# A change to a kernel

A Trainium2 kernel in raw Bass. Each change is traced through the code before it is run; then its result is given, and at the end why.

## The inputs

The reference program's inputs, by name, type and shape:

~~~text
x: float32 [16, 128, 512]
ctx_2048: float32 [16, 128, 512]
L0_xattn_Wq: float32 [512, 128]
L0_xattn_Wkv: float32 [1024, 128]
L0_xattn_Wout: float32 [128, 512]
L0_xattn_bout: float32 [128]
L0_ffn_w_gate: float32 [2048, 512]
L0_ffn_w_up: float32 [2048, 512]
L0_ffn_w_down: float32 [512, 2048]
L1_xattn_Wq: float32 [128, 128]
L1_xattn_bq: float32 [128]
L1_xattn_Wk: float32 [128, 128]
L1_xattn_bk: float32 [128]
L1_xattn_Wv: float32 [128, 128]
L1_xattn_bv: float32 [128]
L1_xattn_Wo: float32 [128, 128]
L1_xattn_bo: float32 [128]
L1_ffn_gate_weight: float32 [32, 512]
L1_ffn_gate_up_proj: float32 [32, 384, 512]
L1_ffn_down_proj: float32 [32, 512, 192]
L1_ffn_similarity: float32 [32, 32]
~~~

## The kernel

This version passes the check below. Parts that the changes do not touch are left out, as marked.

~~~python
import concourse.bass as bass
from concourse import mybir
from contextlib import ExitStack
F32 = mybir.dt.float32
F16 = mybir.dt.float16
BF16 = mybir.dt.bfloat16
U32 = mybir.dt.uint32
I32 = mybir.dt.int32
ACT = mybir.ActivationFunctionType
ALU = mybir.AluOpType
AX = mybir.AxisListType
P = 128
B, S, D = 16, 128, 512
KD = D // P
H = 8
DH0 = 64
DH1 = 16
FF = 2048
NC_ = FF // P
E, TOPK, SEL = 32, 8, 4
# ... lines 21 to 26 stand in the diff
MAGIC = 12582912.0
WS = 64.0
HS = 2.0 ** -10
def block_products(nc, out, pairs, start, stop):
    for n, (a, b) in enumerate(pairs):
        last = nc.tensor.matmul(out, a, b, start=start and n == 0, stop=stop and n == len(pairs) - 1)
    return last
def layer_norm_scales(nc, tag, stats, mv, rstd):
    with ExitStack() as ctx:
        veps = ctx.enter_context(nc.sbuf_tensor(tag + "veps", [P, B], F32))
        root = ctx.enter_context(nc.sbuf_tensor(tag + "root", [P, B], F32))
        t = ctx.enter_context(nc.sbuf_tensor(tag + "newton", [P, B], F32))
        step = ctx.enter_context(nc.semaphore(tag + "ln_step"))
        rooted = ctx.enter_context(nc.semaphore(tag + "ln_rooted"))
        block = ctx.enter_context(nc.Block())
        @block.vector
        def _(dve):
            for b in range(B):
                dve.bn_aggr(mv[:, b, :], stats[:, b, :]).then_inc(step, 1)
            dve.wait_ge(step, B)
            dve.tensor_scalar(veps[:, :], mv[:, :, 1], LN_EPS, None, ALU.add).then_inc(step, 1)
            dve.wait_ge(rooted, 1)
            dve.reciprocal(rstd[:, :], root[:, :]).then_inc(step, 1)
            dve.wait_ge(step, B + 2)
            dve.tensor_tensor(t[:, :], rstd[:, :], rstd[:, :], ALU.mult).then_inc(step, 1)
# ... lines 52 to 54 left out
            dve.tensor_scalar(t[:, :], t[:, :], -0.5, 1.5, ALU.mult, ALU.add).then_inc(step, 1)
            dve.wait_ge(step, B + 5)
            dve.tensor_tensor(rstd[:, :], rstd[:, :], t[:, :], ALU.mult).then_inc(step, 1)
        @block.scalar
        def _(act):
            act.wait_ge(step, B + 1)
            act.activation(root[:, :], veps[:, :], ACT.Sqrt).then_inc(rooted, 1)
def split_weights(nc, tag, items):
    with ExitStack() as ctx:
        loaded = ctx.enter_context(nc.semaphore(tag + "w_loaded"))
        scaled = ctx.enter_context(nc.semaphore(tag + "w_scaled"))
        high = ctx.enter_context(nc.semaphore(tag + "w_high"))
        block = ctx.enter_context(nc.Block())
        @block.sync
        def _(sp):
            for src, raw, _, _ in items:
                sp.dma_start(raw, src).then_inc(loaded, 16)
            sp.wait_ge(loaded, 16 * len(items))
        @block.gpsimd
        def _(pool):
            pool.wait_ge(loaded, 16 * len(items))
            for _, raw, _, _ in items:
                pool.tensor_scalar(raw, raw, WS, None, ALU.mult).then_inc(scaled, 1)
        @block.scalar
        def _(act):
            for n, (_, raw, hi, _) in enumerate(items):
                act.wait_ge(scaled, n + 1)
                act.activation(hi, raw, ACT.Copy).then_inc(high, 1)
        @block.vector
        def _(dve):
            for n, (_, raw, hi, lo) in enumerate(items):
                dve.wait_ge(high, n + 1)
                dve.tensor_tensor(lo, raw, hi, ALU.subtract)
# ... lines 88 to 90 left out
        def _(pool):
            nc.clear_and_free_semaphores(semaphores)
def dynamic(t, i):
    if isinstance(i, int):
        return t[:, i, :]
    return t[:, bass.ds(i, 1), :].rearrange("p a n -> p (a n)")
def need(eng, sem, count):
    if not isinstance(count, int) or count > 0:
        eng.wait_ge(sem, count)
# ... lines 100 to 113 left out
def attention(nc, layer, x_all, stats, mv, rstd, d):
# ... lines 115 to 123 left out
    MR = 64 if L0 else 96
# ... lines 125 to 129 left out
    with ExitStack() as ctx:
        sb = lambda n, s, t: ctx.enter_context(nc.sbuf_tensor(f"a{layer}_{n}", s, t))
        sem = lambda n: semaphores.append(nc.alloc_semaphore(name=f"a{layer}_{n}")) or semaphores[-1]
        ps = lambda n, s: ctx.enter_context(nc.psum_tensor(f"a{layer}_{n}", s, F32))
        if L0:
# ... lines 135 to 138 left out
            with nc.sbuf_tensor("a0_wraw", [P, 3, H * DH0], F32) as raw:
# ... lines 140 to 145 left out
        else:
# ... lines 147 to 153 left out
            with nc.sbuf_tensor("a1_wraw", [P, 5, P], F32) as raw:
# ... lines 155 to 172 left out
        sums = sb("sums", [P, 2, D], F32)
# ... lines 174 to 186 left out
        block = ctx.enter_context(nc.Block())
# ... lines 188 to 254 left out
            def turn(batch):
                n2, n1 = after(batch, 0, 2 * H)[0], after(batch, 0, H)[0]
                if exists(n2):
                    need(sp, inputs_split, n2[0])
                    load_context(n2[0])
                if exists(n1):
                    stack(n1)
# ... lines 262 to 649 left out
        sb = lambda n, s, t: ctx.enter_context(nc.sbuf_tensor("qw_" + n, s, t))
        sem = lambda n: ctx.enter_context(nc.semaphore("qw_" + n))
        raw = sb("raw", [P, 3, N], F32)
        part = sb("part", [P, 3, P], F32)
# ... lines 654 to 657 left out
        loaded, step, one_set, summed = [sem(f"loaded{n}") for n in range(3)], sem("step"), sem("one_set"), sem("summed")
        block = ctx.enter_context(nc.Block())
        @block.sync
        def _(sp):
            for n, name in enumerate(("wgT", "wuT", "wdT")):
                sp.dma_start(raw[:, n, :].rearrange("p (k n) -> p k n", k=N // d[name].shape[1]),
                             d[name].rearrange("(k p) n -> p k n", p=P)).then_inc(loaded[n], 16)
            for n in range(3):
                sp.wait_ge(loaded[n], 16)
        @block.gpsimd
        def _(pool):
            pool.memset(ones[:, :], 1.0).then_inc(one_set, 1)
        @block.tensor
        def _(pe):
            pe.wait_ge(one_set, 1)
            for n in range(3):
                pe.wait_ge(step, 9 * n + 2)
                nc.tensor.matmul(total[:, n:n + 1], ones[:, :], psum_in[:, n:n + 1], start=True, stop=True).then_inc(summed, 1)
# ... lines 676 to 679 left out
                def link(ins):
                    at[0] += 1
                    ins.then_inc(step, 1)
                    dve.wait_ge(step, at[0])
# ... lines 684 to 695 left out
def ternary_ffn(nc, x_all, stats, mv, rstd, ident, d):
    G = 4
    NA, NB = 4, 4
    with ExitStack() as ctx:
        sb = lambda n, s, t: ctx.enter_context(nc.sbuf_tensor("f_" + n, s, t))
        sem = lambda n: ctx.enter_context(nc.semaphore("f_" + n))
# ... lines 702 to 729 left out
        ps_gu = ctx.enter_context(nc.psum_tensor("f_gu", [P, 4, G * P], F32))
        ps_f = ctx.enter_context(nc.psum_tensor("f_f", [P, 4, NA * P], F32))
        const_in, const_set, gmean_set = sem("const_in"), sem("const_set"), sem("gmean_set")
# ... lines 733 to 741 left out
        block = ctx.enter_context(nc.Block())
# ... lines 743 to 747 left out
        def _(sp):
            sp.dma_start(r[:, :], d["had"]).then_inc(const_in, 16)
            sp.dma_start(ident32[:, :], d["ident"]).then_inc(const_in, 16)
            sp.wait_ge(const_in, 32)
        @block.gpsimd
        def _(pool):
            pool.sem_inc(low_done, C2)
            pool.memset(ones[:, :], 1.0).then_inc(const_set, 1)
            pool.memset(magic[:, :], MAGIC).then_inc(const_set, 1)
            pool.wait_ge(const_in, 32)
            pool.tensor_copy(wide(had[:, :, :]), r[:, :]).then_inc(const_set, 1)
            with pool.Fori(0, B // G) as g:
                for a in range(NA):
                    pool.wait_ge(high_done, NA * g + a + 1)
                    pool.tensor_tensor(hl[:, NB * a:NB * a + NB, :], h[:, a % 2, :, :], hh[:, NB * a:NB * a + NB, :],
                                       ALU.subtract).then_inc(low_done, 1)
        @block.tensor
        def _(pe):
# ... lines 766 to 785 left out
            def turn(g, last_turn):
# ... lines 787 to 813 left out
                for t in range(G):
# ... lines 815 to 821 left out
                    for c in range(NC_):
                        last = nc.tensor.transpose(qT_ps[:, c, :], q[:, P * c:P * c + P], ident[:, :])
# ... lines 824 to 836 left out
        def _(act):
# ... lines 838 to 841 left out
            xT = ps_gu[:, 3, :].bitcast(BF16)[:, 0:KD * P].rearrange("p (k n) -> p k n", n=P)
# ... lines 843 to 870 left out
        def _(dve):
# ... lines 872 to 876 left out
            at = [0]
            done = [0]
            def link(ins):
                at[0] += 1
                ins.then_inc(step, 1)
                dve.wait_ge(step, done[0] + at[0])
# ... lines 883 to 903 left out
            def turn(g, last_turn):
# ... lines 905 to 939 left out
                for t in range(G):
# ... lines 941 to 943 left out
                    dve.tensor_scalar(q[:, :], r[:, :], -MAGIC, 127.0, ALU.add, ALU.min).then_inc(q2_ready, 1)
# ... lines 945 to 950 left out
                    dve.scalar_tensor_tensor(xb, ps_gu[:, 2, :], small[:, t % 2, 5:6], xb, ALU.mult, ALU.add).then_inc(y_added, 1)
                    dve.wait_ge(y_added, i + 1 + C)
                    dve.bn_stats(dynamic(stats, i), xb)
                if not last_turn:
                    assert at[0] == STEPS
# ... lines 956 to 959 left out
def mixture_of_experts(nc, x_all, mv, rstd, ident, d, out):
    T = B
    with ExitStack() as ctx:
        sb = lambda n, s, t: ctx.enter_context(nc.sbuf_tensor("m_" + n, s, t))
        xT = sb("xT", [P, 2 * KD, T * P], F16)
        comb = sb("comb", [P, T, E], F32)
# ... lines 966 to 977 stand in the diff
def lower_kept(eng, flags):
    return eng.value_load(flags[0:1, 1:2], min_val=0, max_val=1)
def ahead(e, k):
    n, q, half = e
    return (n + k, (q + k) % 2, half + (q + k) // 2)
def over_tiles(eng, turn):
    for n in range(3):
        turn((n, n % 2, n // 2))
    with eng.Fori(1, B // 2 - 1) as it:
        turn((2 * it + 1, 1, it))
        turn((2 * it + 2, 0, it + 1))
    turn((B - 1, 1, B // 2 - 1))
def scatter_tokens(pool, slot, tokens, table, idx_now, tok_now, set_, scattered, held, first):
    def turn(tile):
        n, q, half = tile
        need(pool, scattered[q], 16 * SEL * half)
        pool.sem_inc(held, 1)
        at = TOPK * n + first
        pool.tensor_copy(idx_now[:, q, :], slot[:, at:at + SEL] if isinstance(n, int) else slot[:, bass.ds(at, SEL)]).then_inc(set_, 1)
        pool.tensor_copy(tok_now[:, q:q + 1], tokens[:, n:n + 1] if isinstance(n, int) else tokens[:, bass.ds(n, 1)]).then_inc(set_, 1)
        need(pool, set_, 2 * n + 2)
        pool.sem_inc(held, 1)
        for k in range(SEL):
            pool.indirect_dma_start(table, bass.IndirectOffsetOnAxis(ap=idx_now[:, q, k:k + 1], axis=0), tok_now[:, q:q + 1], None,
                                    bounds_check=E * CAP - 1, oob_is_err=False).then_inc(scattered[q], 16)
# ... lines 1003 to 1009 stand in the diff
        sem = lambda n: ctx.enter_context(nc.semaphore("r_" + n))
        held = sem("waits_held")
        gw_h, gw_l = sb("gw_h", [P, KD * E], F16), sb("gw_l", [P, KD * E], F16)
        with nc.sbuf_tensor("r_gw_raw", [P, KD * E], F32) as raw:
            split_weights(nc, "r_", [(d["gate_w"], raw[:, :], gw_h[:, :], gw_l[:, :])])
        ident16 = sb("ident16", [P, P], F16)
        ident32 = sb("ident32", [P, P], F32)
        before = sb("before", [P, P], F32)
        before_b, ones_b = sb("before_b", [P, P], BF16), sb("ones_b", [P, P], BF16)
        iota = sb("iota", [P, E], F32)
        logits = sb("logits", [P, T, E], F32)
# ... lines 1021 to 1029 stand in the diff
        with nc.sbuf_tensor("r_xn", [P, 2, D], F32) as xn, nc.sbuf_tensor("r_xs", [P, 2, 2 * D], F16) as xs, \
                nc.psum_tensor("r_t", [P, 2, 2 * KD, P], F16) as ps_t, nc.psum_tensor("r_l", [P, 2, D], F32) as ps_l, nc.Block() as block:
            @block.sync
            def _(sp):
                sp.dma_start(ident32[:, :], d["ident"]).then_inc(const_in, 16)
                sp.dma_start(iota[:, :], d["iota"]).then_inc(const_in, 16)
                sp.dma_start(before[:, :], d["before"]).then_inc(const_in, 16)
# ... lines 1037 to 1059 stand in the diff
                    need(pool, high, n + 1)
                    pool.tensor_tensor(xs[:, q, D:2 * D], xn[:, q, :], xs[:, q, 0:D], ALU.subtract).then_inc(split, 1)
                over_tiles(pool, turn)
            @block.tensor
            def _(pe):
                def logit(tile):
# ... lines 1066 to 1068 left out
                    tok = slice(P * n, P * n + P) if isinstance(n, int) else bass.ds(P * n, P)
                    block_products(nc, ps_l[:, q, 0:E], [(xT[:, s * KD + k, tok], g[:, E * k:E * k + E]) for s in range(2)
                                                         for g in (gw_h, gw_l) for k in range(KD)], True, True).then_inc(logit_done, 1)
                def turn(tile):
                    n, q, _ = tile
                    need(pe, split, n + 1)
                    need(pe, kept, n - 1)
                    for m in range(2 * KD):
                        last = nc.tensor.transpose(ps_t[:, q, m, :], xs[:, q, P * m:P * m + P], ident16[:, :])
                    last.then_inc(tposed, 1)
                    if not (isinstance(n, int) and n == 0):
                        logit(ahead(tile, -1))
                pe.wait_ge(id_set, 1)
# ... lines 1082 to 1084 left out
            def _(act):
                def keep(tile):
# ... lines 1087 to 1089 left out
                    act.activation(xT[:, :, tok], ps_t[:, q, :, :], ACT.Copy).then_inc(kept, 1)
                def turn(tile):
                    n, q, half = tile
                    need(act, normed, n + 1)
                    need(act, tposed, n - 1)
                    need(act, row_stored[q], 16 * half)
                    act.activation(xs[:, q, 0:D], xn[:, q, :], ACT.Copy).then_inc(high, 1)
                    if not (isinstance(n, int) and n == 0):
                        keep(ahead(tile, -1))
# ... lines 1099 to 1101 left out
            def _(dve):
                dve.wait_ge(const_in, 48)
                dve.tensor_copy(ident16[:, :], ident32[:, :]).then_inc(id_set, 1)
                dve.tensor_copy(before_b[:, :], before[:, :])
                dve.memset(ones_b[:, :], 1.0)
                def keep(tile):
                    n, q, _ = tile
                    need(dve, logit_done, n + 1)
                    dve.tensor_scalar(dynamic(logits, n), ps_l[:, q, 0:E], 1 / WS, None, ALU.mult).then_inc(logit_kept, 1)
                def turn(tile):
                    n, q, _ = tile
                    need(dve, split, n - 1)
                    dve.tensor_scalar(xn[:, q, :], dynamic(x_all, n), dynamic(mv, n)[:, 0:1], dynamic(rstd, n), ALU.subtract, ALU.mult).then_inc(normed, 1)
                    if not (isinstance(n, int) and n < 2):
                        keep(ahead(tile, -2))
# ... lines 1117 to 1123 left out
        idx = sb("idx", [P, T, K], U32)
# ... lines 1125 to 1131 left out
        tmp8 = sb("tmp8", [P, T * K, E], F32)
# ... lines 1133 to 1136 left out
        base = sb("base", [P, E], F32)
# ... lines 1138 to 1142 left out
        idx_now, tok_now = sb("idx_now", [P, 2, SEL], U32), sb("tok_now", [P, 2], U32)
        ps_oh = ctx.enter_context(nc.psum_tensor("r_oh", [P, 4, P], F32))
        ps_s = ctx.enter_context(nc.psum_tensor("r_s", [P, 4, P], F32))
        ps_place = ctx.enter_context(nc.psum_tensor("r_ps_place", [P, 2, T, E], F32))
# ... lines 1147 to 1156 stand in the diff
                act.activation(expd[:, :, :], probs[:, :, :], ACT.Exp).then_inc(exp_done, 1)
            @block.gpsimd
            def _(pool):
                pool.wait_ge(slots_made, 1)
                scatter_tokens(pool, slot, tokens, table, idx_now, tok_now, set_upper, scattered_upper, held, 0)
                pool.wait_ge(slots_made, 2)
                pool.wait_ge(flagged, 1)
                with pool.If(lower_kept(pool, flags) > 0):
                    scatter_tokens(pool, slot, tokens, table, idx_now, tok_now, set_lower, scattered_lower, held, SEL)
            @block.tensor
            def _(pe):
                def count(part):
                    pe.wait_ge(masked, part + 1)
# ... lines 1170 to 1173 left out
                    block_products(nc, ps_count[:, part, 0:E], [(ones_b[:, :], mask[:, part, t, :]) for t in range(T)], True, True).then_inc(counted, 1)
                count(0)
                pe.wait_ge(oh_ready, 1)
                for g in range(T // 4):
                    if g > 0:
                        pe.wait_ge(oht_kept, g)
                    for t in range(4):
                        last = nc.tensor.transpose(ps_oh[:, t, :], onehot[:, K * (4 * g + t) + SEL:K * (4 * g + t) + K, :].rearrange("p k e -> p (k e)"),
                                                   ident32[:, :])
                    last.then_inc(oht, 1)
# ... lines 1184 to 1186 left out
                    for t in range(4):
                        last = nc.tensor.matmul(ps_s[:, t, :], ohT[:, 4 * g + t, :], simb[:, :, :].rearrange("p k e -> p (k e)"), start=True, stop=True)
                    last.then_inc(sim_done, 1)
                count(1)
            @block.vector
            def _(dve):
                at = [0]
                def link(ins):
                    at[0] += 1
                    ins.then_inc(step, 1)
                    dve.wait_ge(step, at[0])
# ... lines 1198 to 1217 left out
                for t in range(T):
                    last = dve.max(top[:, t, :], probs[:, t, :])
                link(last)
                for t in range(T):
                    last = dve.max_index(idx[:, t, :], top[:, t, :], probs[:, t, :])
# ... lines 1223 to 1237 left out
                dve.tensor_copy(slot8[:, :, 0:SEL], v4(slot_f[:, :])).then_inc(slots_made, 1)
# ... lines 1239 to 1258 left out
                dve.tensor_copy(mask[:, 1, :, :], place[:, :, :]).then_inc(masked, 1)
                link(dve.tensor_scalar(away[:, :], eq[:, :], -NO_SLOT, NO_SLOT, ALU.mult, ALU.add))
                dve.wait_ge(counted, 2)
# ... lines 1262 to 1265 left out
                dve.tensor_copy(slot8[:, :, SEL:K], v4(slot_f[:, :])).then_inc(slots_made, 1)
                link(dve.tensor_reduce(flags_f[:, 1:2], counts[:, 1, :], AX.X, ALU.max))
                link(dve.tensor_tensor(counts[:, 0, :], counts[:, 0, :], counts[:, 1, :], ALU.add))
                link(dve.tensor_reduce(flags_f[:, 0:1], counts[:, 0, :], AX.X, ALU.max))
                link(dve.tensor_scalar(flags_f[:, 1:2], flags_f[:, 1:2], 0.5, None, ALU.is_ge))
                link(dve.tensor_scalar(flags_f[:, 0:1], flags_f[:, 0:1], float(CAP), None, ALU.is_le))
                dve.tensor_copy(flags[:, :], flags_f[0:1, :]).then_inc(flagged, 1)
                for j in range(SEL):
                    link(dve.tensor_tensor(eq[:, :], cand[:, j, :], best[:, :], ALU.is_equal))
                    link(dve.tensor_tensor(eq[:, :], eq[:, :], rem[:, :], ALU.mult))
                    link(dve.tensor_tensor(rem[:, :], rem[:, :], eq[:, :], ALU.subtract))
                    link(dve.tensor_reduce(moved[:, :], v4(eq[:, :]), AX.X, ALU.add))
# ... lines 1278 to 1285 stand in the diff
    WD = 2 * D
    with ExitStack() as ctx:
        sb = lambda n, s, t: ctx.enter_context(nc.sbuf_tensor("s_" + n, s, t))
        sem = lambda n: ctx.enter_context(nc.semaphore("s_" + n))
# ... lines 1290 to 1297 stand in the diff
        h_h = sb("h_h", [P, 2, 2, CAP], F16)
        h_l = sb("h_l", [P, 2, CAP], F16)
        y = sb("y", [P, 2, SB, D], F32)
        ps_gu = ctx.enter_context(nc.psum_tensor("s_gu", [P, 3, D], F32))
        ps_t = ctx.enter_context(nc.psum_tensor("s_t", [P, 2, 2 * KD, P], F16))
        ps_y = ctx.enter_context(nc.psum_tensor("s_ps_y", [P, 2, D], F32))
        ident16 = sb("ident16", [P, P], F16)
        ident32 = sb("ident32", [P, P], F32)
        (held, h_zero, id_in, id_set, gu_high, dn_high, gu_split, dn_split, tposed, kept_act, kept_dve, gu_done, silued, h_made,
# ... lines 1307 to 1313 stand in the diff
                turn((n, n, 0))
            with eng.Fori(1, E // 2 - 2) as it:
                for q in range(2):
                    turn((2 * it + q, q, it))
            for n in range(E - 4, E):
                turn((n, n % 2, n // 2))
        def is_expert(e):
            return not isinstance(e[0], int) or 0 <= e[0] < E
        @block.sync
        def _(sp):
            with sp.If(slots_suffice(sp, flags) > 0):
                def load_indices(e):
# ... lines 1326 to 1331 stand in the diff
                    dn = d["dnT"][n] if isinstance(n, int) else d["dnT"][bass.ds(n, 1), :, :].rearrange("a k n -> (a k) n")
                    sp.dma_start(raw[:, q, 0:GU].rearrange("p (k n) -> p k n", k=KD), gu.rearrange("(k p) n -> p k n", p=P)).then_inc(loaded[q], 16)
# ... lines 1334 to 1344 stand in the diff
                        need(sp, gathered[n1[1]], 16 * SB * (n1[2] + 1))
                        load_indices(n3)
                    if is_expert(n2):
# ... lines 1348 to 1355 stand in the diff
                load_weights((0, 0, 0))
                load_weights((1, 1, 0))
# ... lines 1358 to 1367 stand in the diff
            with pool.If(slots_suffice(pool, flags) > 0):
                def gather(e):
# ... lines 1370 to 1375 stand in the diff
                                                bounds_check=B * P - 1, oob_is_err=False).then_inc(gathered[q], 16)
                def turn(e):
                    n, q, _ = e
                    if is_expert(ahead(e, 2)):
                        gather(ahead(e, 2))
                    need(pool, h_made, n + 1)
                    need(pool, y_done, SB * (n - 1))
                    pool.sem_inc(held, 1)
# ... lines 1384 to 1393 stand in the diff
                def transposes(e):
                    n, q, half = e
                    need(pe, gathered[q], 16 * SB * (half + 1))
                    for j in range(SB):
                        if j == 0:
                            need(pe, kept_act, 2 * n)
                        elif j == 1:
                            need(pe, kept_dve, n)
# ... lines 1402 to 1408 stand in the diff
                    need(pe, gu_split, n + 1)
                    need(pe, kept_act, 2 * n + 2)
                    need(pe, kept_dve, n + 1)
                    need(pe, h_made, n)
                    for m in range(3):
                        pairs = []
                        for k in range(KD):
                            w = slice(k * 2 * DFF + P * m, k * 2 * DFF + P * m + P)
                            pairs += [(gu_h[:, q, w], xT[:, q, k, :]), (gu_h[:, q, w], xT[:, q, KD + k, :]), (gu_l[:, q, w], xT[:, q, k, :])]
                        block_products(nc, ps_gu[:, m, 0:CAP], pairs, True, True).then_inc(gu_done, 1)
# ... lines 1419 to 1430 left out
                def turn(e):
                    gate_up(e)
                    if is_expert(ahead(e, 1)):
                        transposes(ahead(e, 1))
                    if is_expert(ahead(e, -1)):
                        down(ahead(e, -1))
                pe.wait_ge(id_set, 1)
# ... lines 1438 to 1441 left out
        def _(act):
            with act.If(slots_suffice(act, flags) > 0):
                def gate_up_high(e):
                    n, q, half = e
# ... lines 1446 to 1452 left out
                def keep(e):
                    n, q, _ = e
                    for j in range(2):
                        need(act, tposed, SB * n + j + 1)
                        act.activation(xT[:, q, :, P * j:P * j + P], ps_t[:, (SB * q + j) % 2, :, :], ACT.Copy).then_inc(kept_act, 1)
                def turn(e):
                    n, q, _ = e
                    if is_expert(ahead(e, 1)):
                        gate_up_high(ahead(e, 1))
                    need(act, gu_done, 3 * n + 1)
                    act.activation(sg[:, 0, :], ps_gu[:, 0, 0:CAP], ACT.Silu, scale=1 / WS)
                    need(act, gu_done, 3 * n + 2)
                    act.activation(sg[LO, 1, :], ps_gu[0:DB, 1, 0:CAP], ACT.Silu, scale=1 / WS).then_inc(silued, 1)
                    if is_expert(ahead(e, 1)):
                        keep(ahead(e, 1))
                        down_high(ahead(e, 1))
# ... lines 1469 to 1473 left out
        def _(dve):
            with dve.If(slots_suffice(dve, flags) > 0):
# ... lines 1476 to 1481 left out
                    need(dve, dn_high, n + 1)
                    dve.scalar_tensor_tensor(dn_l[:, q, :], raw[:, q, GU:GU + WD], WS, dn_h[:, q, :], ALU.mult, ALU.subtract).then_inc(dn_split, 1)
                def keep(e):
# ... lines 1485 to 1496 stand in the diff
                        gate_up_low(ahead(e, 1))
                    need(dve, silued, n + 1)
                    need(dve, h_split, n)
                    need(dve, h_stacked, n)
                    dve.scalar_tensor_tensor(h[LO, 1, :], ps_gu[LO, 1, 0:CAP], 1 / WS, sg[LO, 1, :], ALU.mult, ALU.mult)
                    need(dve, gu_done, 3 * n + 3)
                    dve.scalar_tensor_tensor(h[:, 0, :], ps_gu[:, 2, 0:CAP], 1 / WS, sg[:, 0, :], ALU.mult, ALU.mult).then_inc(h_made, 1)
                    if is_expert(ahead(e, 1)):
# ... lines 1505 to 1510 stand in the diff
                        down_low(ahead(e, 1))
                dve.wait_ge(id_in, 16)
                dve.tensor_copy(ident16[:, :], ident32[:, :]).then_inc(id_set, 1)
                dve.wait_ge(h_zero, 1)
# ... lines 1515 to 1583 stand in the diff
    NS = U * TG
    DB = DFF - P
    LO = slice(P - DB, P)
    GU = KD * 2 * DFF
    with ExitStack() as ctx:
        sb = lambda n, s, t: ctx.enter_context(nc.sbuf_tensor("e_" + n, s, t))
        sem = lambda n: ctx.enter_context(nc.semaphore("e_" + n))
        waits_held = sem("waits_held")
        raw = sb("raw", [P, GU + 2 * D], F32)
        w_h, w_l = sb("w_h", [P, U, GU + 2 * D], F16), sb("w_l", [P, U, GU + 2 * D], F16)
# ... lines 1594 to 1596 left out
        ps_gu = ctx.enter_context(nc.psum_tensor("e_gu", [P, 6, D], F32))
        ps_y = ctx.enter_context(nc.psum_tensor("e_y", [P, 2, D], F32))
        raw_zero, loaded, highed, w_split = sem("raw_zero"), sem("loaded"), sem("highed"), sem("w_split")
        gu_done, silued, h_made, h_high, h_split, y_done, y_added, stored = (sem(n) for n in (
            "gu_done", "silued", "h_made", "h_high", "h_split", "y_done", "y_added", "stored"))
        C2, C_Y = 2, 8
        block = ctx.enter_context(nc.Block())
        @block.sync
        def _(sp):
            with sp.If(slots_suffice(sp, flags) < 1):
                sp.wait_ge(raw_zero, 2)
                def load(e):
                    gu = d["guT"][e] if isinstance(e, int) else d["guT"][bass.ds(e, 1), :, :].rearrange("a k n -> (a k) n")
                    dn = d["dnT"][e] if isinstance(e, int) else d["dnT"][bass.ds(e, 1), :, :].rearrange("a k n -> (a k) n")
                    sp.dma_start(raw[:, 0:GU].rearrange("p (k n) -> p k n", k=KD), gu.rearrange("(k p) n -> p k n", p=P)).then_inc(loaded, 16)
                    sp.dma_start(raw[:, GU:GU + D], dn[0:P, :]).then_inc(loaded, 16)
                    sp.dma_start(raw[LO, GU + D:GU + 2 * D], dn[P:DFF, :]).then_inc(loaded, 16)
# ... lines 1614 to 1617 left out
                sp.wait_ge(loaded, 48 * E)
                sp.wait_ge(y_added, E * T + C2)
                for q in range(4):
                    sp.dma_start(out[4 * q:4 * q + 4, :, :].rearrange("b p n -> p b n"), x_all[:, 4 * q:4 * q + 4, :]).then_inc(stored, 16)
                sp.wait_ge(stored, 64)
# ... lines 1623 to 1639 left out
        def _(pe):
            with pe.If(slots_suffice(pe, flags) < 1):
                pe.sem_inc(y_done, C_Y)
                def gate_up(n, s):
# ... lines 1644 to 1647 left out
                    for m in range(3):
# ... lines 1649 to 1653 left out
                        last = block_products(nc, ps_gu[:, 3 * p + m, :], pairs, True, True)
# ... lines 1655 to 1681 left out
                def turn(it, last):
                    for s in range(NS):
                        n = NS * it + s
                        act.wait_ge(gu_done, n + 1)
                        p = s % 2
                        act.activation(sg[:, p, 0, :], ps_gu[:, 3 * p, :], ACT.Silu, scale=1 / WS)
                        act.activation(sg[LO, p, 1, :], ps_gu[0:DB, 3 * p + 1, :], ACT.Silu, scale=1 / WS).then_inc(silued, 1)
                        if s % TG == 1 and not (last and s // TG == U - 1):
                            u = s // TG
                            weight_highs(U * it + u + 1, (u + 1) % U)
# ... lines 1692 to 1696 left out
        def _(dve):
            with dve.If(slots_suffice(dve, flags) < 1):
# ... lines 1699 to 1704 left out
                def add(n, s):
                    for t in range(4):
                        tile = TG * (s % TG) + t
                        dve.wait_ge(y_done, 4 * n + t + 1 + C_Y)
                        e = expert[0] + s // TG
                        w = comb[:, tile, e:e + 1] if isinstance(e, int) else comb[:, tile, bass.ds(e, 1)]
                        dve.scalar_tensor_tensor(x_all[:, tile, :], ps_y[:, t % 2, :], w, x_all[:, tile, :], ALU.mult, ALU.add).then_inc(y_added, 1)
# ... lines 1712 to 1731 left out
def build(nc, d, out):
    with ExitStack() as ctx:
        sb = lambda n, s, t: ctx.enter_context(nc.sbuf_tensor(n, s, t))
        x_all = sb("x_all", [P, B, D], F32)
        stats = sb("stats", [P, B, 6], F32)
        mv = sb("mv", [P, B, 2], F32)
        rstd = sb("rstd", [P, B], F32)
        ident = sb("ident", [P, P], BF16)
        x_loaded = [ctx.enter_context(nc.semaphore(f"x_loaded{q}")) for q in range(4)]
        with nc.sbuf_tensor("ident_f", [P, P], F32) as ident_f, nc.semaphore("id_loaded") as id_loaded, nc.Block() as block:
            @block.sync
            def _(sp):
                sp.dma_start(ident_f[:, :], d["ident"]).then_inc(id_loaded, 16)
                for q in range(4):
                    sp.dma_start(x_all[:, 4 * q:4 * q + 4, :], d["x"][4 * q:4 * q + 4, :, :].rearrange("b p n -> p b n")).then_inc(x_loaded[q], 16)
                for q in range(4):
                    sp.wait_ge(x_loaded[q], 16)
            @block.vector
            def _(dve):
                dve.wait_ge(id_loaded, 16)
                dve.tensor_copy(ident[:, :], ident_f[:, :])
                for b in range(B):
                    if b % 4 == 0:
                        dve.wait_ge(x_loaded[b // 4], 16)
                    dve.bn_stats(stats[:, b, :], x_all[:, b, :])
# ... lines 1757 to 1768 left out
    half = DH1 // 2
# ... lines 1770 to 1794 left out
    arr["iota"] = np.tile(np.arange(E, dtype=np.float32), (P, 1))
# ... lines 1796 to 1814 left out
~~~

## The check

Each version is built for the chip and then run in the instruction-level simulator with its race detector on. The run must end, and the outputs must be finite and agree with the reference within bounds. A version can fail by a data race, a semaphore race, a deadlock, NaN or inf, wrong values, a read of memory that it has not written, or a refusal by the build. The simulator fills memory that was never written with NaN and refuses most reads of bytes that still belong to an earlier tile.

## Change 1, to the kernel above

~~~diff
--- before.py
+++ after.py
@@ -21,6 +21,7 @@
 SB = 3
 CAP = SB * P
 NO_SLOT = 2.0 ** 20
+ROW = D + E
 DFF = 192
 LN_EPS = 1e-5
 Q_EPS = 1e-5
@@ -966,12 +967,12 @@
         w8 = sb("w8", [P, T * TOPK], F32)
         slot = sb("slot", [P, T * TOPK], U32)
         flags = sb("flags", [1, 2], I32)
-        rows = nc.dram_tensor("m_rows", (T * P, 2 * D), F16, kind="Internal").ap()
+        rows = nc.dram_tensor("m_rows", (T * P, ROW), F32, kind="Internal").ap()
         table = nc.dram_tensor("m_table", (E * CAP, 1), U32, kind="Internal").ap()
-        y_slots = nc.dram_tensor("m_y", (E * CAP, D), F32, kind="Internal").ap()
-        route(nc, xT, comb, w8, slot, flags, rows, table, x_all, mv, rstd, ident, d)
-        experts_on_slots(nc, flags, rows, table, y_slots, d)
-        combine_slots(nc, flags, w8, slot, y_slots, x_all, out)
+        sums = nc.dram_tensor("m_sums", (T * P + CAP, D), F32, kind="Internal").ap()
+        route(nc, xT, comb, w8, slot, flags, rows, table, sums, x_all, mv, rstd, ident, d)
+        experts_on_slots(nc, flags, rows, comb, table, sums, d)
+        copy_sums(nc, flags, sums, out)
         experts_on_all(nc, flags, xT, comb, x_all, d, out)
 def slots_suffice(eng, flags):
     return eng.value_load(flags[0:1, 0:1], min_val=0, max_val=1)
@@ -1003,7 +1004,7 @@
     over_tiles(pool, turn)
     for q in range(2):
         pool.wait_ge(scattered[q], 16 * SEL * (B // 2))
-def route(nc, xT, comb, w8, slot, flags, rows, table, x_all, mv, rstd, ident, d):
+def route(nc, xT, comb, w8, slot, flags, rows, table, sums, x_all, mv, rstd, ident, d):
     T, K = B, TOPK
     with ExitStack() as ctx:
         sb = lambda n, s, t: ctx.enter_context(nc.sbuf_tensor("r_" + n, s, t))
@@ -1021,9 +1022,10 @@
         simb = sb("simb", [P, 4, E], F32)
         simd = sb("simd", [P, P], F32)
         tokens = sb("tokens", [P, T], U32)
-        zeros = sb("zeros", [P, E * CAP // P], U32)
-        const_in, sim_zero, sim_in, id_set, table_zeroed, pool_set = (sem(n) for n in (
-            "const_in", "sim_zero", "sim_in", "id_set", "table_zeroed", "pool_set"))
+        empty = sb("empty", [P, E, SB], U32)
+        spare = sb("spare", [P, SB, D], F32)
+        const_in, sim_zero, sim_in, id_set, table_zeroed, pool_set, sums_set = (sem(n) for n in (
+            "const_in", "sim_zero", "sim_in", "id_set", "table_zeroed", "pool_set", "sums_set"))
         normed, high, split, tposed, kept, logit_done, logit_kept = (sem(n) for n in (
             "normed", "high", "split", "tposed", "kept", "logit_done", "logit_kept"))
         row_stored = [sem("row_stored0"), sem("row_stored1")]
@@ -1037,23 +1039,28 @@
                 sp.wait_ge(sim_zero, 1)
                 for k in range(4):
                     sp.dma_start(simb[E * k:E * k + E, k, :], d["sim"]).then_inc(sim_in, 16)
-                sp.wait_ge(pool_set, 1)
-                sp.dma_start(table.rearrange("(p n) o -> p (n o)", p=P), zeros[:, :]).then_inc(table_zeroed, 16)
+                sp.wait_ge(pool_set, 2)
+                sp.dma_start(table.rearrange("(e p j) o -> p e (j o)", p=P, j=SB), empty[:, :, :]).then_inc(table_zeroed, 16)
+                sp.dma_start(sums[T * P:T * P + CAP, :].rearrange("(p j) n -> p j n", j=SB), spare[:, :, :]).then_inc(sums_set, 16)
+                for n in range(T):
+                    sp.dma_start(sums[P * n:P * n + P, :], x_all[:, n, :]).then_inc(sums_set, 16)
                 def turn(tile):
                     n, q, _ = tile
                     need(sp, split, n + 1)
-                    dst = rows[P * n:P * n + P, :] if isinstance(n, int) else rows[bass.ds(P * n, P), :]
-                    sp.dma_start(dst, xs[:, q, :]).then_inc(row_stored[q], 16)
+                    dst = rows[P * n:P * n + P, 0:D] if isinstance(n, int) else rows[bass.ds(P * n, P), 0:D]
+                    sp.dma_start(dst, xs[:, q, :].bitcast(F32)).then_inc(row_stored[q], 16)
                 over_tiles(sp, turn)
                 sp.wait_ge(sim_in, 64)
                 sp.wait_ge(const_in, 48)
                 sp.wait_ge(table_zeroed, 16)
+                sp.wait_ge(sums_set, 16 * (T + 1))
                 for q in range(2):
                     sp.wait_ge(row_stored[q], 16 * T // 2)
             @block.gpsimd
             def _(pool):
                 pool.memset(simb[:, :, :], 0.0).then_inc(sim_zero, 1)
-                pool.memset(zeros[:, :], 0).then_inc(pool_set, 1)
+                pool.memset(spare[:, :, :], 0.0).then_inc(pool_set, 1)
+                pool.iota(empty[:, :, :], [[0, E], [1, SB]], base=T * P, channel_multiplier=SB).then_inc(pool_set, 1)
                 pool.iota(tokens[:, :], [[P, T]], base=0, channel_multiplier=1)
                 def turn(tile):
                     n, q, _ = tile
@@ -1147,10 +1154,15 @@
         ps_count = ctx.enter_context(nc.psum_tensor("r_ps_count", [P, 2, D], F32))
         step, exp_in, exp_done, oh_ready, oht, oht_kept, sim_done, sims_kept = (sem(n) for n in (
             "step", "exp_in", "exp_done", "oh_ready", "oht", "oht_kept", "sim_done", "sims_kept"))
-        masked, counted, slots_made, flagged, set_upper, set_lower = (sem(n) for n in (
-            "masked", "counted", "slots_made", "flagged", "set_upper", "set_lower"))
+        masked, counted, slots_made, flagged, set_upper, set_lower, weighed, weights_stored = (sem(n) for n in (
+            "masked", "counted", "slots_made", "flagged", "set_upper", "set_lower", "weighed", "weights_stored"))
         scattered_upper, scattered_lower = [sem("su0"), sem("su1")], [sem("sl0"), sem("sl1")]
         with nc.Block() as block:
+            @block.sync
+            def _(sp):
+                sp.wait_ge(weighed, 1)
+                sp.dma_start(rows[:, D:ROW].rearrange("(t p) n -> p t n", p=P), comb[:, :, :]).then_inc(weights_stored, 16)
+                sp.wait_ge(weights_stored, 16)
             @block.scalar
             def _(act):
                 act.wait_ge(exp_in, 1)
@@ -1278,8 +1290,8 @@
                     link(dve.tensor_tensor(w_tk[:, :, j], moved[:, :], weights[:, :, j], ALU.add))
                 link(dve.tensor_scalar(w8[:, :], w8[:, :], 1 / WS, None, ALU.mult))
                 link(dve.tensor_tensor(tmp8[:, :, :], onehot[:, :, :], over(w8[:, :], E), ALU.mult))
-                link(dve.tensor_reduce(comb[:, :, :], tmp8[:, :, :].rearrange("p (t k) e -> p t e k", k=K), AX.X, ALU.add))
-def experts_on_slots(nc, flags, rows, table, y_slots, d):
+                dve.tensor_reduce(comb[:, :, :], tmp8[:, :, :].rearrange("p (t k) e -> p t e k", k=K), AX.X, ALU.add).then_inc(weighed, 1)
+def experts_on_slots(nc, flags, rows, comb, table, sums, d):
     DB = DFF - P
     LO = slice(P - DB, P)
     GU = KD * 2 * DFF
@@ -1290,8 +1302,9 @@
         raw = sb("raw", [P, 2, GU + WD], F32)
         gu_h, gu_l = sb("gu_h", [P, 2, GU], F16), sb("gu_l", [P, 2, GU], F16)
         dn_h, dn_l = sb("dn_h", [P, 2, WD], F16), sb("dn_l", [P, 2, WD], F16)
-        idx = sb("idx", [P, 2, SB], U32)
-        xg = sb("xg", [P, 2, SB, 2 * D], F16)
+        idx, dest = sb("idx", [P, 2, SB], U32), sb("dest", [P, 2, SB], U32)
+        share = sb("share", [P, 2, SB], F32)
+        xg = sb("xg", [P, 2, SB, ROW], F32)
         xT = sb("xT", [P, 2, 2 * KD, CAP], F16)
         sg = sb("sg", [P, 2, CAP], F32)
         h = sb("h", [P, 2, CAP], F32)
@@ -1307,7 +1320,8 @@
          h_high, h_split, h_stacked, y_done, y_copied) = (sem(n) for n in (
              "held h_zero id_in id_set gu_high dn_high gu_split dn_split tposed kept_act kept_dve gu_done silued h_made "
              "h_high h_split h_stacked y_done y_copied").split())
-        idx_in, loaded, gathered, y_stored = ([sem(f"{n}{q}") for q in range(2)] for n in ("idx_in", "loaded", "gathered", "y_stored"))
+        idx_in, dest_in, loaded, gathered, y_sent = ([sem(f"{n}{q}") for q in range(2)] for n in ("idx_in", "dest_in", "loaded", "gathered", "y_sent"))
+        rows_clear, shared = sem("rows_clear"), sem("shared")
         block = ctx.enter_context(nc.Block())
         def over_experts(eng, turn):
             for n in (0, 1):
@@ -1326,6 +1340,11 @@
                     n, q, _ = e
                     src = table[CAP * n:CAP * n + CAP, :] if isinstance(n, int) else table[bass.ds(CAP * n, CAP), :]
                     sp.dma_start(idx[:, q, :], src.rearrange("(p j) o -> p (j o)", j=SB)).then_inc(idx_in[q], 16)
+                def load_places(e):
+                    n, q, half = e
+                    need(sp, y_sent[q], 16 * SB * half)
+                    src = table[CAP * n:CAP * n + CAP, :] if isinstance(n, int) else table[bass.ds(CAP * n, CAP), :]
+                    sp.dma_start(dest[:, q, :], src.rearrange("(p j) o -> p (j o)", j=SB)).then_inc(dest_in[q], 16)
                 def load_weights(e):
                     n, q, _ = e
                     gu = d["guT"][n] if isinstance(n, int) else d["guT"][bass.ds(n, 1), :, :].rearrange("a k n -> (a k) n")
@@ -1334,11 +1353,6 @@
                     sp.dma_start(raw[:, q, GU:GU + D], dn[0:P, :]).then_inc(loaded[q], 16)
                     for at in (0, P - DB):
                         sp.dma_start(raw[at:at + DB, q, GU + D:GU + WD], dn[P:DFF, :]).then_inc(loaded[q], 16)
-                def store(e):
-                    n, q, _ = e
-                    need(sp, y_copied, SB * n + SB)
-                    dst = y_slots[CAP * n:CAP * n + CAP, :] if isinstance(n, int) else y_slots[bass.ds(CAP * n, CAP), :]
-                    sp.dma_start(dst.rearrange("(p j) n -> p (j n)", j=SB), y[:, q, :, :].rearrange("p j n -> p (j n)")).then_inc(y_stored[q], 16)
                 def turn(e):
                     n1, n2, n3 = ahead(e, 1), ahead(e, 2), ahead(e, 3)
                     if is_expert(n3):
@@ -1348,8 +1362,7 @@
                         need(sp, gu_split, e[0] + 1)
                         need(sp, dn_split, e[0] + 1)
                         load_weights(n2)
-                    if is_expert(ahead(e, -1)):
-                        store(ahead(e, -1))
+                    load_places(e)
                 load_indices((0, 0, 0))
                 load_indices((1, 1, 0))
                 sp.dma_start(ident32[:, :], d["ident"]).then_inc(id_in, 16)
@@ -1358,10 +1371,10 @@
                 sp.wait_ge(gathered[0], 16 * SB)
                 load_indices((2, 0, 1))
                 over_experts(sp, turn)
-                store((E - 1, 1, E // 2 - 1))
                 for q in range(2):
-                    sp.wait_ge(y_stored[q], 16 * E // 2)
+                    sp.wait_ge(y_sent[q], 16 * SB * (E // 2))
                     sp.wait_ge(idx_in[q], 16 * E // 2)
+                    sp.wait_ge(dest_in[q], 16 * E // 2)
                     sp.wait_ge(loaded[q], 64 * E // 2)
         @block.gpsimd
         def _(pool):
@@ -1370,6 +1383,7 @@
                     n, q, half = e
                     need(pool, idx_in[q], 16 * half + 16)
                     need(pool, tposed, SB * (n - 1))
+                    need(pool, shared, n - 1)
                     pool.sem_inc(held, 1)
                     for j in range(SB):
                         pool.indirect_dma_start(xg[:, q, j, :], None, rows, bass.IndirectOffsetOnAxis(ap=idx[:, q, j:j + 1], axis=0),
@@ -1384,10 +1398,25 @@
                     pool.tensor_copy(h_h[:, q, :, :], h[:, :, :]).then_inc(h_high, 1)
                     need(pool, h_high, n + 1)
                     pool.tensor_tensor(h_l[:, q, :], h[:, 0, :], h_h[:, q, 0, :], ALU.subtract).then_inc(h_split, 1)
+                    if is_expert(ahead(e, -1)):
+                        send(ahead(e, -1))
+                def send(e):
+                    n, q, half = e
+                    need(pool, dest_in[q], 16 * half + 16)
+                    _, before_q, before_half = ahead(e, -1)
+                    need(pool, y_sent[before_q], 16 * SB * (before_half + 1))
+                    for j in range(SB):
+                        need(pool, y_copied, SB * n + j + 1)
+                        pool.sem_inc(held, 1)
+                        pool.indirect_dma_start(sums, bass.IndirectOffsetOnAxis(ap=dest[:, q, j:j + 1], axis=0), y[:, q, j, :], None,
+                                                compute_op=ALU.add).then_inc(y_sent[q], 16)
                 pool.memset(h[:, 1, :], 0.0).then_inc(h_zero, 1)
+                pool.memset(xg[:, :, :, :], 0.0).then_inc(rows_clear, 1)
+                pool.wait_ge(rows_clear, 1)
                 gather((0, 0, 0))
                 gather((1, 1, 0))
                 over_experts(pool, turn)
+                send((E - 1, 1, E // 2 - 1))
         @block.tensor
         def _(pe):
             with pe.If(slots_suffice(pe, flags) > 0):
@@ -1402,7 +1431,7 @@
                         else:
                             need(pe, kept_act, 2 * n + 1)
                         for m in range(2 * KD):
-                            last = nc.tensor.transpose(ps_t[:, (SB * q + j) % 2, m, :], xg[:, q, j, P * m:P * m + P], ident16[:, :])
+                            last = nc.tensor.transpose(ps_t[:, (SB * q + j) % 2, m, :], xg[:, q, j, 0:D].bitcast(F16)[:, P * m:P * m + P], ident16[:, :])
                         last.then_inc(tposed, 1)
                 def gate_up(e):
                     n, q, _ = e
@@ -1485,12 +1514,20 @@
                     n, q, _ = e
                     need(dve, tposed, SB * n + SB)
                     dve.tensor_copy(xT[:, q, :, 2 * P:3 * P], ps_t[:, (SB * q + 2) % 2, :, :]).then_inc(kept_dve, 1)
+                def keep_shares(e):
+                    n, q, half = e
+                    need(dve, gathered[q], 16 * SB * (half + 1))
+                    need(dve, y_copied, SB * (n - 1))
+                    shares = xg[:, q, :, :]
+                    at = slice(D + n, D + n + 1) if isinstance(n, int) else bass.ds(D + n, 1)
+                    dve.tensor_copy(share[:, q, :], shares[:, :, at].rearrange("p j o -> p (j o)")).then_inc(shared, 1)
                 def copy_out(e):
                     n, q, half = e
-                    need(dve, y_stored[q], 16 * half)
+                    need(dve, shared, n + 1)
+                    need(dve, y_sent[q], 16 * SB * half)
                     for j in range(SB):
                         need(dve, y_done, SB * n + j + 1)
-                        dve.tensor_copy(y[:, q, j, :], ps_y[:, (SB * q + j) % 2, :]).then_inc(y_copied, 1)
+                        dve.tensor_scalar(y[:, q, j, :], ps_y[:, (SB * q + j) % 2, :], share[:, q, j:j + 1], None, ALU.mult).then_inc(y_copied, 1)
                 def turn(e):
                     n, q, _ = e
                     if is_expert(ahead(e, 1)):
@@ -1505,6 +1542,8 @@
                         keep(ahead(e, 1))
                     if is_expert(ahead(e, -1)):
                         copy_out(ahead(e, -1))
+                    if is_expert(ahead(e, 1)):
+                        keep_shares(ahead(e, 1))
                     need(dve, h_high, n + 1)
                     dve.tensor_tensor(h_h[0:DB, q, 1, :], h[LO, 1, :], h_h[LO, q, 1, :], ALU.subtract).then_inc(h_stacked, 1)
                     if is_expert(ahead(e, 1)):
@@ -1515,69 +1554,20 @@
                 gate_up_low((0, 0, 0))
                 down_low((0, 0, 0))
                 keep((0, 0, 0))
+                keep_shares((0, 0, 0))
                 over_experts(dve, turn)
                 copy_out((E - 1, 1, E // 2 - 1))
-def combine_slots(nc, flags, w8, slot, y_slots, x_all, out):
+def copy_sums(nc, flags, sums, out):
     with ExitStack() as ctx:
-        sb = lambda n, s, t: ctx.enter_context(nc.sbuf_tensor("c_" + n, s, t))
-        sem = lambda n: ctx.enter_context(nc.semaphore("c_" + n))
-        idx_now = sb("idx_now", [P, 2, SEL], U32)
-        yg = sb("yg", [P, 2, SEL, D], F32)
-        held, cleared, stored = sem("held"), sem("cleared"), sem("stored")
-        idx_set, partial, added = ([sem(n + "_lower"), sem(n + "_upper")] for n in ("idx_set", "partial", "added"))
-        gathered = [[sem(f"gathered{part}{q}") for q in range(2)] for part in range(2)]
+        stored = ctx.enter_context(nc.semaphore("c_stored"))
         block = ctx.enter_context(nc.Block())
-        LOWER, UPPER = 0, 1
-        @block.gpsimd
-        def _(pool):
-            with pool.If(slots_suffice(pool, flags) > 0):
-                def gather(part, first):
-                    def turn(tile):
-                        n, q, half = tile
-                        need(pool, added[part], n - 1)
-                        pool.sem_inc(held, 1)
-                        src = slot[:, TOPK * n + first:TOPK * n + first + SEL] if isinstance(n, int) else slot[:, bass.ds(TOPK * n + first, SEL)]
-                        pool.tensor_copy(idx_now[:, q, :], src).then_inc(idx_set[part], 1)
-                        need(pool, idx_set[part], n + 1)
-                        pool.sem_inc(held, 1)
-                        for k in range(SEL):
-                            pool.indirect_dma_start(yg[:, q, k, :], None, y_slots, bass.IndirectOffsetOnAxis(ap=idx_now[:, q, k:k + 1], axis=0),
-                                                    bounds_check=E * CAP - 1, oob_is_err=False).then_inc(gathered[part][q], 16)
-                    over_tiles(pool, turn)
-                with pool.If(lower_kept(pool, flags) > 0):
-                    pool.memset(yg[:, :, :, :], 0.0).then_inc(cleared, 1)
-                    pool.wait_ge(cleared, 1)
-                    gather(LOWER, SEL)
-                    pool.wait_ge(added[LOWER], B)
-                gather(UPPER, 0)
-        @block.vector
-        def _(dve):
-            with dve.If(slots_suffice(dve, flags) > 0):
-                def add(part, first):
-                    def turn(tile):
-                        n, q, half = tile
-                        need(dve, gathered[part][q], 16 * SEL * (half + 1))
-                        for k in range(SEL):
-                            at = TOPK * n + first + k
-                            w = w8[:, at:at + 1] if isinstance(n, int) else w8[:, bass.ds(at, 1)]
-                            if k > 0:
-                                need(dve, partial[part], (SEL - 1) * n + k)
-                            dve.scalar_tensor_tensor(dynamic(x_all, n), yg[:, q, k, :], w, dynamic(x_all, n), ALU.mult, ALU.add).then_inc(
-                                added[part] if k == SEL - 1 else partial[part], 1)
-                    over_tiles(dve, turn)
-                with dve.If(lower_kept(dve, flags) > 0):
-                    add(LOWER, SEL)
-                add(UPPER, 0)
         @block.sync
         def _(sp):
             with sp.If(slots_suffice(sp, flags) > 0):
-                def turn(tile):
-                    n = tile[0]
-                    need(sp, added[UPPER], n + 1)
-                    dst = out[n, :, :] if isinstance(n, int) else out[bass.ds(n, 1), :, :].rearrange("a p n -> p (a n)")
-                    sp.dma_start(dst, dynamic(x_all, n)).then_inc(stored, 16)
-                over_tiles(sp, turn)
-                sp.wait_ge(stored, 16 * B)
+                for q in range(4):
+                    part = sums[B * P // 4 * q:B * P // 4 * q + B * P // 4, :]
+                    sp.dma_start(out[4 * q:4 * q + 4, :, :].rearrange("b p n -> (b p) n"), part).then_inc(stored, 16)
+                sp.wait_ge(stored, 64)
 def experts_on_all(nc, flags, xT, comb, x_all, d, out):
     T, TG = B, 4
     U = 2
~~~

### Trace

1. The hunks, in order.
   - `ROW = D + E` = 544.
   - `rows` becomes (2048, 544) F32. `y_slots` gives way to `sums` (2432, 512) F32.
   - `route` gains `empty`, `spare` and `sums_set`. The table is filled with `empty`, and `sums` with `spare` and `x_all`. Row stores bitcast `xs`.
   - A new sync section stores `comb` into `rows[:, D:ROW]` after `weighed`. The last reduce loses its `link`.
   - The expert phase gains `dest`, `share`, `dest_in`, `y_sent`, `rows_clear` and `shared`. `xg` becomes F32 rows of 544.
   - `store` leaves. `load_places`, `send` and `keep_shares` come in. `copy_out` multiplies by `share`.
   - `combine_slots` gives way to `copy_sums`.

2. Index layout. `iota` with `[[0, E], [1, SB]]`, base 2048 and multiplier 3 gives 2048+3p+j, so 2048 to 2431. `sums` has 2048+384 = 2432 rows, so the scatter stays inside. The table view `(e p j)` matches the `(p j)` view in both loads. `tokens` holds 128t+p, which is row `P * n + p` in `rows` and in `sums`. The comb store `(t p) n -> p t n` uses the same numbering.

3. Initial writes of `sums` and `table`. The sync engine waits `pool_set` 2, raised by the spare memset and the empty iota, both on Pool. Both sources are then written. There are 17 DMAs on `sums_set`, and the wait is 16*(16+1) = 272, the full total. `x_all` is only read here. Each block's end separates these writes from later phases.

4. The row store. `xs[:, q, :]` is 1024 F16, bitcast to 512 F32, which equals `0:D`. PE reads `xg[:, q, j, 0:D].bitcast(F16)`, 1024 halves, so `P * m` up to m=7 fits. The start is a multiple of 544*4 bytes, so it is aligned.

5. The weights. `weighed` is raised by the reduce that writes `comb`, and sync waits for it and then for `weights_stored`. The removed `link` wait had no later DVE reader in that block. Does `comb` equal the old `w8` weights? The reduce sums `onehot*w8` over k after the 1/WS scale, and `experts_on_all` uses it for the same product. Could a token sit twice in one expert and be counted double? Upper experts come from `max_index`. Merged lower ones have their weight moved and, as far as the printed lines go, are masked through `place`. The lines forming `place` are left out; nothing printed shows a duplicate.

6. Padding rows. Index ≥2048 fails `bounds_check=B * P - 1` with `oob_is_err=False`, so the gather skips those rows. `pool.memset(xg...)` with `rows_clear` awaited comes before the first gather, so skipped rows hold zero at first and later an older expert's finite row. Their product is added to spare rows only, which `copy_sums` never reads (it reads 0 to 2047). No NaN arises.

7. Is `xg` overwritten before the shares are read? `gather(n)` waits `shared` n-1, that is `keep_shares` of 0..n-2, plus `tposed` 3(n-1). For n=2 it needs shared 1, tposed 3. For n=31 it needs 30 and 90. That covers both readers of slot n%2.

8. `share`. `keep_shares(n)` waits `gathered[q]` 48(half+1) and `y_copied` 3(n-1). The previous user of slot q is `copy_out(n-2)`, whose three copies bring y_copied to 3(n-1). `copy_out(n)` waits `shared` n+1, the write by `keep_shares(n)`. The skill page on VectorE says same-engine read after write needs a semaphore, and this is one.

9. `y` and `dest`. `copy_out(n)` and `load_places(n)` wait `y_sent[q]` 48*half. At n=0 that is nothing, at n=6 144 (sends 0, 2, 4), at n=31 720 (fifteen odd sends). `send(n)` waits `dest_in[q]` 16*half+16 and `y_copied` 3n+j+1. `load_places(n+2)` cannot raise `dest_in` earlier, since it waits for send n to finish; no foreign increment can meet these waits.

10. Accumulate ordering. The Trainium skill's DMA page warns that an accumulate beside another access of the same bytes loses writes, and that indices must be unique in one DMA. Within one expert, tokens are distinct and spare rows 3p+j are distinct, across the three DMAs too. Between experts, `send(n)` waits for `y_sent` of n-1. For n=0, `ahead` gives q=1, half=-1, threshold 0, skipped. For n=1 it is q=0, 48. For n=2it-1 it is q=0, half it-1, threshold 48*it, right. For n=31 it is q=0, half 15, threshold 768, right. Pool issues send n-1 earlier in its own stream. All accumulates to a shared token row are therefore serialised.

11. Deadlock, on a middle turn n.
    - Pool: gather n+2 (idx from sync turn n-1, shared n+1 from DVE turn n-1), then h work, then send n-1.
    - Send n-1 needs dest from sync turn n-1 and copies from DVE turn n. DVE `copy_out(n-1)` precedes its `h_high` wait and needs send n-3, issued in Pool turn n-2.
    - PE `down(n-1)` follows transposes(n+1), whose gather is in Pool turn n-1. `keep_shares(n+1)` needs that same gather.
    - Sync turn n waits gather n+1, the splits of n, then send n-2, issued in Pool turn n-1.
    - Every edge points backward or to an earlier point of the same turn. First turns skip absent experts, and `send(31)` follows the loop, with `copy_out(31)` on DVE.

12. End counts. `y_sent[q]` 48*16 = 768, `dest_in[q]` 256. All sixteen `load_places` per parity are issued, one per turn. Matches.

13. Legality. `tensor_scalar` reads PSUM with an SBUF [P,1] scalar of F32, one tensor input. Pool touches only SBUF and DRAM. The accumulating DMA is issued from GpSimd, which the DMA page requires. `copy_sums` is DRAM to DRAM with 512 rows of 2 KiB, far below 65,535 descriptors per engine. `shares[:, :, at].rearrange("p j o -> p (j o)")` merges a size-1 dim; `dynamic` merges one too, though in the outer place. The Trainium skill does not say how the builder treats it.

14. Space. `xg` grows by 768 bytes and `spare` takes 6144 in `route`; the route total cannot be formed from printed lines. The expert phase is about 90 KiB beside about 70 KiB of lasting tensors, and fits.

15. Weighing. No certain fault appears. The riskiest new access is the accumulate into `sums`, closed by `need(pool, y_sent[before_q], 16 * SB * (before_half + 1))` and the distinct spare rows. What remains is a builder refusal or a detector that treats three concurrent scatters as overlapping, though `scatter_tokens` also keeps several in flight on one table. The forecast is a pass.

Verdict before the run: it passes the check (chance of passing: 73 in 100).

### Result

The version passed the check. It also gave the right result on a Trainium2 chip.

## Why change 1 passed

A near version produced NaN or inf:

~~~text
NonfiniteError: m_comb has 239 nan elements, 0.182342529296875%
~~~

From that version to this one (the hunks that bear on the fault; 4 others are left out):

~~~diff
--- before.py
+++ after.py
@@ -22,5 +22,5 @@
 CAP = SB * P
 NO_SLOT = 2.0 ** 20
-ROW = 2 * D + 2 * E
+ROW = D + E
 DFF = 192
 LN_EPS = 1e-5
@@ -968,5 +968,5 @@
         slot = sb("slot", [P, T * TOPK], U32)
         flags = sb("flags", [1, 2], I32)
-        rows = nc.dram_tensor("m_rows", (T * P, ROW), F16, kind="Internal").ap()
+        rows = nc.dram_tensor("m_rows", (T * P, ROW), F32, kind="Internal").ap()
         table = nc.dram_tensor("m_table", (E * CAP, 1), U32, kind="Internal").ap()
         sums = nc.dram_tensor("m_sums", (T * P + CAP, D), F32, kind="Internal").ap()
@@ -1048,6 +1048,6 @@
                     n, q, _ = tile
                     need(sp, split, n + 1)
-                    dst = rows[P * n:P * n + P, 0:2 * D] if isinstance(n, int) else rows[bass.ds(P * n, P), 0:2 * D]
-                    sp.dma_start(dst, xs[:, q, :]).then_inc(row_stored[q], 16)
+                    dst = rows[P * n:P * n + P, 0:D] if isinstance(n, int) else rows[bass.ds(P * n, P), 0:D]
+                    sp.dma_start(dst, xs[:, q, :].bitcast(F32)).then_inc(row_stored[q], 16)
                 over_tiles(sp, turn)
                 sp.wait_ge(sim_in, 64)
@@ -1162,5 +1162,5 @@
             def _(sp):
                 sp.wait_ge(weighed, 1)
-                sp.dma_start(rows[:, 2 * D:ROW].rearrange("(t p) n -> p t n", p=P), comb[:, :, :].bitcast(F16)).then_inc(weights_stored, 16)
+                sp.dma_start(rows[:, D:ROW].rearrange("(t p) n -> p t n", p=P), comb[:, :, :]).then_inc(weights_stored, 16)
                 sp.wait_ge(weights_stored, 16)
             @block.scalar
@@ -1541,7 +1541,8 @@
                     if is_expert(ahead(e, 1)):
                         keep(ahead(e, 1))
-                        keep_shares(ahead(e, 1))
                     if is_expert(ahead(e, -1)):
                         copy_out(ahead(e, -1))
+                    if is_expert(ahead(e, 1)):
+                        keep_shares(ahead(e, 1))
                     need(dve, h_high, n + 1)
                     dve.tensor_tensor(h_h[0:DB, q, 1, :], h[LO, 1, :], h_h[LO, q, 1, :], ALU.subtract).then_inc(h_stacked, 1)
~~~

The easiest place to break was the type under which mixed rows travel. A row carries F16 halves of x and F32 weights, so in these two versions, with `rows` declared F32 or F16, one group is moved under the other's type.

The passing version declares `rows` as F32 and stores `comb[:, :, :]` untouched, while `xs[:, q, :].bitcast(F32)` carries the halves. That direction is safe by arithmetic: in a pair of finite F16 values the upper half's exponent is at most 11110, so the F32 exponent field is at most 247, never 255.

The near version stored `comb[:, :, :].bitcast(F16)`. The low half of an F32 weight is mantissa bits and can spell an F16 NaN. The message fits exactly: 128\*16\*32\*2 = 131072 halves, and 239/131072 is 0.18234%; over 65536 F32 values it would be 0.365%. The deciding rule, that the simulator tests a DMA's source for NaN under its access type, is read from the tensor name and the count in the message, which does not name the DMA. A copy without a cast should carry the bits unharmed, so a chip would likely not mind that store (not run).

The near version also had a stall the run never reached, if its `keep_shares`, which is not printed, waits as the passing one does. `keep_shares(ahead(e, 1))` waits `y_copied` 3n before `copy_out(n-1)`, on the same engine, raises it to 3n; at n=1 it needs 3 with 0 present. The passing order puts `copy_out` first.

The trace in hindsight. The forecast was right. The pass rests mainly on steps 7 to 10, whose thresholds recount correctly: shared 30 and tposed 90 at n=31, `y_sent` 144 at n=6 and 720 at n=31, and 768 for the send before n=31. Step 4 checked the bitcast only for size and alignment, never for NaN patterns, which is where the near version failed. Step 11 left out the edge from `keep_shares(n+1)` to `copy_out(n-1)` through `y_copied` 3n, the one that order decides. Step 5 rested partly on the left-out lines that form `place`. The result settles the doubts on the size-1 rearrange in step 13, the route space in step 14 and the three concurrent scatters in step 15.

To carry over. When one buffer comes to hold F16 and F32 data, check which bit patterns each DMA view can show: finite F16 pairs never read as F32 NaN, but F32 halves can read as F16 NaN. When a new wait joins an engine's turn, check that the increments it needs do not come later on that same engine.
